# A change to a kernel

A Trainium2 kernel in raw Bass. Each change is traced through the code before it is run; then its result is given, and at the end why.

## The inputs

From the reference program:

~~~python
kernel_name = 'mk_hybrid_d1_jaxref_r8_fd46b3'
~~~

The reference program's inputs, by name, type and shape:

~~~text
L0_attn_a_X: float32 [1, 2048, 128]
L0_attn_a_Wq: float32 [4, 128, 128]
L0_attn_a_Wk: float32 [4, 128, 128]
L0_attn_a_Wv: float32 [4, 128, 128]
L0_attn_a_Wg: float32 [4, 128, 128]
L0_attn_a_Wo: float32 [4, 128, 128]
L0_attn_a_W1: float32 [4, 128, 256]
L0_attn_a_W2: float32 [4, 256, 128]
L0_attn_a_ln_scale: float32 [128]
L0_attn_a_ln_bias: float32 [128]
L0_attn_a_gn_scale: float32 [4, 128]
L0_attn_a_gn_bias: float32 [4, 128]
L0_attn_b_conv_w: float32 [128, 1, 4]
L0_attn_b_conv_b: float32 [128]
L0_attn_b_qk_w: float32 [256, 128]
L0_attn_b_v_w: float32 [256, 128]
L0_attn_b_g_w: float32 [256, 128]
L0_attn_b_g_b: float32 [256]
L0_attn_b_o_w: float32 [128, 256]
L0_attn_b_ln_g: float32 [128]
L0_attn_b_ln_b: float32 [128]
L0_attn_b_freqs: float32 [16, 16]
L0_attn_b_gamma: float32 [16, 1, 1]
L0_ffn_gate_w: float32 [8, 128]
L0_ffn_shared_gate: float32 [256, 128]
L0_ffn_shared_up: float32 [256, 128]
L0_ffn_shared_down: float32 [128, 256]
L0_ffn_r_gate: float32 [8, 256, 128]
L0_ffn_r_up: float32 [8, 256, 128]
L0_ffn_r_down: float32 [8, 128, 256]
~~~

## The kernel

This version passes the check below. Parts that the changes do not touch are left out, as marked.

~~~python
from contextlib import ExitStack
import numpy as np
import concourse.bass as bass
from concourse import mybir
ALU = mybir.AluOpType
ACT = mybir.ActivationFunctionType
AX = mybir.AxisListType
F32 = mybir.dt.float32
I32 = mybir.dt.int32
P = 128
T = 2048
NCH = T // P
D = 128
LAYERS, HEADS, DH, FA = 4, 8, 16, 256
QUARTER = HEADS // 2
GROUPS = NCH // 2
# ... lines 17 to 22 stand in the diff
STEP_SCALE = (3 / 8) ** 0.2
SEED_SCALE = -(STEP_SCALE / 2) ** (1 / 3)
SEED = float(0x5F3759DF) + float(np.log2(-SEED_SCALE)) * 2.0 ** 23 - 2.0 ** 31 + 30000.0
def routing_tables():
    earlier = (np.arange(P)[:, None] < np.arange(P)[None, :]).astype(np.float32)
    ones = np.ones((P, P), np.float32)
    rows = [EXPERTS - np.arange(EXPERTS), np.arange(TILES),
            (np.arange(EXPERTS * NCH) % NCH != 0)]
    return np.concatenate([earlier, ones] + [np.tile(r.astype(np.float32)[None], (P, 1)) for r in rows], 1)
def retention_tables():
    gam = (np.float32(1.0) - np.exp(np.linspace(np.log(1 / 32), np.log(1 / 64), HEADS))
           .astype(np.float32)).astype(np.float64)
    inv = (np.float32(1.0) / np.power(np.float32(10000.0), np.arange(0, DH, 2, dtype=np.float32)
                                      / np.float32(DH))).astype(np.float32)
    ang = (np.arange(T, dtype=np.float32)[:, None] * inv[None, :]).astype(np.float64)
    cos, sin = np.cos(ang), np.sin(ang)
    i = np.arange(T) % P
    up = gam[None, :] ** i[:, None]
    down = gam[None, :] ** (-i[:, None].astype(np.float64))
    ct = np.zeros((T, 2, HEADS, DH // 2, 2))
    st = np.zeros((T, 2, HEADS, DH // 2, 2))
# ... lines 44 to 47 left out
    rot = np.stack([ct.reshape(NCH, P, 256), st.reshape(NCH, P, 256)], 0)
    rot = np.ascontiguousarray(rot.transpose(2, 0, 1, 3)).astype(np.float32)
    head = np.arange(D) // DH
    hm = (head[:, None] % QUARTER == np.arange(QUARTER)[None, :]).astype(np.float32)
    block = (head[:, None] == head[None, :]).astype(np.float32)
    causal = (np.arange(P)[:, None] <= np.arange(P)[None, :]).astype(np.float32)
    dec = np.repeat((gam[head] ** P)[:, None], NCH, 1)
    dec[:, NCH - 1] = 0.0
    eye = np.eye(P, dtype=np.float32)
    small = np.concatenate([eye, causal, block, hm, dec, routing_tables()], 1).astype(np.float32)
    return rot, np.ascontiguousarray(small)
def wait(eng, sem, value):
    if isinstance(value, int) and value <= 0:
        return
    eng.wait_ge(sem, value)
def spread(ap, axis, n):
    shape = list(ap.shape)
    shape[axis] = n
    return ap.broadcast_to(shape)
def build(nc, a, outs):
    ctx = ExitStack()
    with ctx:
        def sb(name, shape, dt=F32):
            return ctx.enter_context(nc.sbuf_tensor(name, shape, dt))
        def sem(name):
            return ctx.enter_context(nc.semaphore(name))
        xin = sb("xin", [P, NCH, D])
        resid = sb("resid", [P, NCH, D])
        stats = sb("next_stats", [P, NCH, 6])
        small = sb("small", [P, 5 * P + QUARTER + NCH + EXPERTS + TILES + EXPERTS * NCH])
        eye, causal, block = small[:, 0:P], small[:, P:2 * P], small[:, 2 * P:3 * P]
        headmask = small[:, 3 * P:3 * P + QUARTER]
        decay = small[:, 3 * P + QUARTER:3 * P + QUARTER + NCH]
        banks = ctx.enter_context(nc.psum_tensor("banks", [P, 8, 512], F32))
        at = 3 * P + QUARTER + NCH
        route = {}
        for name, n in (("earlier", P), ("ones", P), ("rev", EXPERTS), ("tile_no", TILES),
                        ("restart", EXPERTS * NCH)):
            route[name] = small[:, at:at + n]
            at += n
        ffn_w = {
            "gate": sb("gate_sb", [P, EXPERTS]),
            "s_gu": sb("s_gu_sb", [P, 4, P]),
# ... lines 91 to 104 stand in the diff
              "o": sb("o_sb", [P, 2, D]), "g_b": sb("g_b_sb", [P, 2]), "conv_w": sb("conv_w_sb", [P, 4]),
              "conv_b": sb("conv_b_sb", [P, 1]), "ln_g": sb("ln_g_sb", [P, D]),
# ... lines 107 to 117 stand in the diff
    yield
    eng.wait_ge(chain, n)
    eng.tensor_tensor(tmp, y, y, ALU.mult).then_inc(chain, 1)
    yield
# ... lines 122 to 139 left out
    eng.scalar_tensor_tensor(out=out, in0=tmp, scalar=5 * STEP_SCALE ** 4, in1=y, op0=ALU.add,
                             op1=ALU.mult).then_inc(done, 1)
def rsqrt(*args):
    for _ in rsqrt_steps(*args):
# ... lines 144 to 150 stand in the diff
        def sb(name, shape, dt=F32):
            return ctx.enter_context(nc.sbuf_tensor(name, shape, dt))
        def sem(name):
            return ctx.enter_context(nc.semaphore(name))
# ... lines 155 to 162 left out
        stats = sb("stats", [P, 4, 6])
# ... lines 164 to 178 left out
        qk = sb("qk", [P, RING, 2, 2, D])
        qkT = sb("qkT", [P, RING, 2, 2, P])
        qexp = sb("qexp", [P, 2, 2, QUARTER, P])
        ve = sb("ve", [P, RING, 2, 4, 2, 2, DH])
        th = sb("th", [P, RING, 2, D])
        gate = sb("gate", [P, RING, 2, D])
        gs = sb("gs", [P, RING, 2, D])
        gb = sb("gb", [P, RING, 2, D])
# ... lines 187 to 189 left out
        yT = sb("yT", [P, 2, P])
        yc = sb("yc", [P, RING, 2, D])
        sq = sb("sq", [P, 2, D])
        gyT = sb("gyT", [P, 2, P])
# ... lines 194 to 205 stand in the diff
            "v_mean", "v_centred",
            "qkT_sb", "qexp_act", "att_raw", "yT_sb", "yc_sb", "sq_ready", "gyT_sb", "xzT_sb", "v_sb",
            "h_sb", "hT_sb",
            "rot_sum", "att_masked_rest", "gsb_ready",
# ... lines 210 to 215 left out
        def pair(t, g):
            p2 = (g & (GROUPS - 1)) * 2
            return t[:, bass.ds(p2, 2), :]
        def layer(g):
            return (g >> 3) & (LAYERS - 1)
        LAG = 7
        def run(step):
            def go(eng):
                for t in range(STEPS + LAG):
                    step(t, t % RING, lambda n: 0 <= t - n < STEPS)
            return go
        with nc.Block() as blk:
            @blk.sync
            def _(sp):
                x_by_chunk = a["X"].rearrange("b (c p) d -> p (b c) d", p=P)
                sp.dma_start(xin[:, 0:EARLY], x_by_chunk[:, 0:EARLY]).then_inc(s["loaded_early_x"], 16)
                sp.dma_start(small[:], a["small"]).then_inc(loaded_small, 16)
                for n, name in enumerate(("Wq", "Wk", "Wv", "Wg")):
                    sp.dma_start(wqkvg[:, 0, n, :], a[name][0]).then_inc(s["loaded_first"], 16)
                for at in range(EARLY, NCH, 4):
                    sp.dma_start(rot[:, :, at:at + 4], a["rot"][:, :, at:at + 4]).then_inc(s["loaded_w"], 16)
                for n, name in enumerate(("Wq", "Wk", "Wv", "Wg")):
                    sp.dma_start(wqkvg[:, 1:, n, :], a[name][1:].rearrange("l c d -> c l d")) \
                      .then_inc(s["loaded_w"], 16)
                sp.dma_start(wo[:], a["Wo"].rearrange("l c d -> c l d")).then_inc(s["loaded_w"], 16)
                sp.dma_start(w1[:], a["W1"].rearrange("l c f -> c l f")).then_inc(s["loaded_w"], 16)
                sp.dma_start(w2[:], a["W2"].rearrange("l (f c) d -> c l f d", c=P)).then_inc(s["loaded_w"], 16)
                sp.dma_start(ffn_w["gate"][:], a["gateT"]).then_inc(loaded_ffn, 16)
# ... lines 244 to 251 stand in the diff
                   .then_inc(s["loaded_first"], 16)
                act.dma_start(lnsb[:, 1:2], a["ln_bias"].rearrange("(c o) -> c o", o=1)) \
                   .then_inc(s["loaded_first"], 16)
                act.dma_start(xin[:, EARLY:], a["X"].rearrange("b (c p) d -> p (b c) d", p=P)[:, EARLY:]) \
                   .then_inc(loaded_x, 16)
                act.dma_start(rot[:, :, 0:EARLY], a["rot"][:, :, 0:EARLY]).then_inc(s["loaded_early_rot"], 16)
                for dst, name in ((gns, "gn_scale"), (gnb, "gn_bias")):
                    act.dma_start(dst[:], a[name].partition_broadcast(P)).then_inc(s["loaded_w"], 16)
                act.wait_ge(s["loaded_first"], 16 * N_FIRST)
                def raw_scores(g, c):
                    wait(act, s["y_ready"], 2 * g + c - 1)
                    wait(act, s["att_ready"], 2 * g + c + 1)
                    act.activation(att[:, c, HALF:HEADS], b_att[:, HALF:HEADS], ACT.Copy) \
                       .then_inc(s["att_raw"], 1)
                def step(t, u, on):
                    if on(4):
                        g, v = t - 4, (u - 4) % RING
                        wait(act, s["gyt_ready"], g - 3)
                        wait(act, s["ytok_ready"], g + 1)
                        act.activation(yc[:, v].rearrange("p a b -> p (a b)"), b_y[:, 0:256], ACT.Copy) \
                           .then_inc(s["yc_sb"], 1)
                    if on(2):
                        g, v = t - 2, (u - 2) % RING
                        wait(act, s["qkt_ready"], g + 1)
                        wait(act, s["y_ready"], 2 * g - 6)
                        act.activation(qkT[:, v].rearrange("p a b c -> p (a b c)"), b_t, ACT.Copy) \
                           .then_inc(s["qkT_sb"], 1)
                    if on(2):
                        g, v = t - 2, (u - 2) % RING
                        wait(act, s["qkT_sb"], g + 1)
                        wait(act, s["att_ready"], 2 * g - 2)
                        for hd in range(QUARTER):
                            ins = act.activation(qexp[:, v % 2, :, hd, :], qkT[:, v, 0], ACT.Copy,
                                                 scale=headmask[:, hd:hd + 1])
                        ins.then_inc(s["qexp_act"], 1)
                    if on(7):
# ... lines 288 to 290 left out
                        act.activation(hT[:].rearrange("p a b -> p (a b)"), b_t, ACT.Copy) \
# ... lines 292 to 304 left out
                    if on(3):
# ... lines 306 to 308 left out
                        act.activation(yT[:].rearrange("p a b -> p (a b)"), b_y[:, 0:256], ACT.Copy) \
                           .then_inc(s["yT_sb"], 1)
                    if on(5):
# ... lines 312 to 314 left out
                        act.activation(gyT[:].rearrange("p a b -> p (a b)"), b_xz[:, 0:256], ACT.Copy) \
                           .then_inc(s["gyT_sb"], 1)
                    if on(4):
                        g, v = t - 4, (u - 4) % RING
# ... lines 319 to 321 left out
                    if on(0):
# ... lines 323 to 326 left out
                        for c in range(2):
                            src = b_vg[:, 256 * c:256 * c + D].rearrange("p (q j d) -> p q j d", q=4, j=2)
                            dst = ve[:, v, c].rearrange("p q e j d -> p q (e j) d")[:, :, 0:4:3, :]
                            act.activation(dst, src, ACT.Copy)
# ... lines 331 to 339 left out
                           .then_inc(s["h_sb"], 1)
                run(step)(act)
            @blk.gpsimd
# ... lines 343 to 349 stand in the diff
                    pool.tensor_tensor(att[:, c, HALF:HEADS], att[:, c, HALF:HEADS],
# ... lines 351 to 356 stand in the diff
                        pool.wait_ge(s["loaded_w"], 16 * N_W)
                        pool.tensor_scalar(gns[:], gns[:], 0.5, None, ALU.mult).then_inc(s["halved"], 1)
                        pool.tensor_scalar(gnb[:], gnb[:], 0.5, None, ALU.mult).then_inc(s["halved"], 1)
                        pool.wait_ge(s["halved"], 2)
                    if on(2):
                        g, v = t - 2, (u - 2) % RING
                        wait(pool, s["gate_ready"], g + 1)
                        wait(pool, s["gy_ready"], g - 3)
                        for dst, tab in ((gs, gns), (gb, gnb)):
                            row = spread(tab[:, bass.ds(layer(g), 1), :], 1, 2)
                            ins = pool.tensor_tensor(dst[:, v], gate[:, v], row, ALU.mult)
                        ins.then_inc(s["gsb_ready"], 1)
                    if on(1):
                        g, v = t - 1, (u - 1) % RING
                        wait(pool, s["rot_ready"], g + 1)
                        wait(pool, s["kv_ready"], g - 3)
                        wait(pool, s["qkt_ready"], g - 3)
                        pool.tensor_tensor(qk[:, v].rearrange("p a b c -> p (a b c)"),
                                           cosq[:].rearrange("p a b -> p (a b)"),
                                           sinq[:].rearrange("p a b -> p (a b)"), ALU.add) \
                            .then_inc(s["rot_sum"], 1)
                    if on(2):
                        masked(t - 2, 0)
                run(step)(pool)
            @blk.tensor
            def _(pe):
                pe.wait_ge(s["loaded_first"], 16 * N_FIRST)
                pe.wait_ge(loaded_small, 16)
                pe.wait_ge(s["zeroed"], 2)
                def scores(g, v, c):
# ... lines 387 to 389 left out
                    for hh in range(2):
                        rows = slice(64 * hh, 64 * hh + 64)
                        ins = pe.matmul(b_att[:, 4 * hh:4 * hh + 4, :], qkT[rows, v, 1, c],
                                        qexp[rows, v % 2, c], start=True, stop=True)
# ... lines 394 to 410 left out
                def step(t, u, on):
                    w = (u - 3) % RING
                    if isinstance(t, int) and t == 5:
                        pe.wait_ge(s["loaded_w"], 16 * N_W)
# ... lines 415 to 424 left out
                    if on(7):
# ... lines 426 to 428 left out
                        for n in range(4):
                            ins = pe.transpose(b_t[:, n * P:n * P + P],
                                               h[:, n // 2, (n % 2) * P:(n % 2) * P + P], eye)
# ... lines 432 to 435 left out
                    if on(7):
# ... lines 437 to 443 left out
                        for c in range(2):
                            for f in range(2):
                                ins = pe.matmul(b_sum[:, c * P:c * P + P], hT[:, 2 * c + f],
                                                w2[:, bass.ds(layer(g), 1), f, :], start=(f == 0),
# ... lines 448 to 521 left out
            def _(dve):
# ... lines 523 to 539 left out
                def normalise_input(part, lo, hi):
                    dve.wait_ge(s["start_rs"], part + 1)
# ... lines 542 to 545 left out
                    dve.wait_ge(s["resid_init"], part + 1)
                def centre_values(part, lo, hi):
# ... lines 548 to 550 left out
                    dve.wait_ge(s["v_mean"], part + 1)
# ... lines 552 to 558 left out
                dve.wait_ge(s["loaded_early_x"], 16)
                input_statistics(0, 0, EARLY, 2)
                normalise_input(0, 0, EARLY)
                dve.wait_ge(s["zeroed"], 2)
                dve.wait_ge(s["loaded_first"], 16 * N_FIRST)
                centre_values(0, 0, 1)
                def masked(g, c):
                    wait(dve, s["y_ready"], 2 * g + c - 1)
                    wait(dve, s["att_ready"], 2 * g + c + 1)
                    dve.tensor_tensor(att[:, c, 0:HALF], b_att[:, 0:HALF],
                                      spread(causal.unsqueeze(1), 1, HALF), ALU.mult).then_inc(s["att_masked"], 1)
# ... lines 570 to 609 left out
                def step(t, u, on):
                    if isinstance(t, int) and t == 1:
                        dve.wait_ge(loaded_x, 16)
                        input_statistics(1, EARLY, NCH, 2 + 3 + RS_LINKS)
                        dve.wait_ge(loaded_small, 16)
                        dve.wait_ge(s["loaded_early_rot"], 16)
                    if isinstance(t, int) and t == EARLY // 2:
                        normalise_input(1, EARLY, NCH)
                        dve.wait_ge(s["loaded_w"], 16 * N_W)
# ... lines 619 to 640 left out
                    if on(6):
                        for c in range(2):
                            ins = dve.bn_stats(stats[:, 2 + c],
                                               resid[:, bass.ds(((t - 6) & 7) * 2 + c, 1), :])
# ... lines 645 to 652 left out
                    if hi > lo:
                        for n in range(lo, hi):
                            ins = dve.bn_aggr(mv[:, n], stats[:, n])
# ... lines 656 to 669 left out
                    if on(1):
                        next(newton)
                        gates(t - 1, (u - 1) % RING)
# ... lines 673 to 675 left out
                    if hi > lo:
                        wait(dve, s["xzt_ready"], t)
                        for n in range(lo, hi):
                            g = t if n < 2 else t - 6
                            ins = dve.tensor_scalar(xz[:, n], resid[:, bass.ds((g & 7) * 2 + n % 2, 1), :],
# ... lines 681 to 685 left out
                    if on(5):
                        g, yv = t - 5, yc[:, v5].rearrange("p c (a d) -> p (c a) d", d=DH)
                        dve.tensor_tensor(yv, yv, spread(rs[:, 4:20].unsqueeze(2), 2, DH), ALU.mult) \
# ... lines 689 to 705 left out
                    if isinstance(t, int) and t >= STEPS:
                        for g in ([GROUPS - LAG - 1] if t == STEPS else []) + [GROUPS - LAG + t - STEPS]:
                            dve.wait_ge(s["x_next"], STEPS - GROUPS + g + 1)
                            p2 = slice(2 * g, 2 * g + 2)
                            dve.tensor_tensor(xin[:, p2], xin[:, p2], resid[:, p2], ALU.add) \
                               .then_inc(s["joined"], 1)
                            dve.wait_ge(s["joined"], g + 1)
                            for c in range(2 * g, 2 * g + 2):
                                dve.bn_stats(out_stats[:, c], xin[:, c])
                run(step)(dve)
def ffn_semaphores(nc, ctx):
    names = ("ones_set", "aggr_done", "rs_chain", "rs_ready", "xn_ready", "xnT_psum",
             "xnT_ready", "logits_ready", "route_chain", "hot_ready", "ranks_ready", "slot_ready",
             "expert_ready", "top_ready", "score_tanh", "xs_ready", "gate_psum", "up_psum", "gate_silu", "hs_ready",
             "shared_ready", "shared_added", "scattered", "xt_psum", "xtT_ready",
             "gu_ready", "silr_ready", "hr_ready", "y_psum", "yt_ready",
# ... lines 722 to 736 stand in the diff
        def sb(name, shape, dt=F32):
            return ctx.enter_context(nc.sbuf_tensor(f"ffn{call}_{name}", shape, dt))
        mv = sb("mv", [P, NCH, 2])
        var, vy, vt, rs = (sb(n, [P, NCH]) for n in ("var", "vy", "vt", "rs"))
        xn = sb("xn", [P, NCH, D])
        xnT = sb("xnT", [P, NCH, P])
        top_logit = sb("top_logit", [P, NCH])
        tied = sb("tied", [P, NCH, EXPERTS])
        first = sb("first", [P, NCH])
        hot = sb("hot", [P, EXPERTS, NCH])
        upto = sb("upto", [P, EXPERTS, NCH])
        place = sb("place", [P, EXPERTS, NCH])
        ntiles, tiles_upto, tiles_before, all_one = (sb(n, [P, EXPERTS]) for n in
                                                     ("ntiles", "tiles_upto", "tiles_before", "all_one"))
        slot_f = sb("slot_f", [P, NCH])
        slot = sb("slot", [P, NCH], mybir.dt.uint32)
        past = sb("past", [P, TILES, EXPERTS])
# ... lines 754 to 772 stand in the diff
                    step(t, t % RING, t // RING, lambda lag: 0 <= t - lag < TILES)
            return go
        with nc.Block() as blk:
            @blk.sync
            def _(sp):
                if tables:
                    tables.load(sp)
# ... lines 780 to 790 stand in the diff
                        sp.wait_ge(s["added"], b + 1)
                        part = slice(BLK * b, BLK * b + BLK)
                        sp.dma_start(rows[:, part], x[:, part]).then_inc(s["out_stored"], 16)
                    sp.wait_ge(s["out_stored"], 16 * NCH // BLK)
            @blk.gpsimd
            def _(pool):
                pool.memset(all_one[:], 1.0).then_inc(s["ones_set"], 1)
# ... lines 798 to 824 stand in the diff
                    act.wait_ge(s["xnT_psum"], b + 1)
                    act.activation(xnT[:, 4 * b:4 * b + 4].rearrange("p a b -> p (a b)"), banks[:, b, :],
                                   ACT.Copy).then_inc(s["xnT_ready"], 1)
                act.wait_ge(s["top_ready"], 1)
                act.activation(score[:], top_logit[:], ACT.Tanh, scale=0.5).then_inc(s["score_tanh"], 1)
                for b in range(NCH // BLK):
                    act.wait_ge(s["gate_psum"], b + 1)
                    wait(act, s["hs_ready"], b)
# ... lines 833 to 839 stand in the diff
                        wait(act, s["gu_ready"], t - 1)
                        act.activation(xtT[:, v], banks[:, v, 0:P], ACT.Copy).then_inc(s["xtT_ready"], 1)
                    if on(1):
                        j, v = t - 1, (u + 1) % 2
                        wait(act, s["gu_ready"], j + 1)
# ... lines 845 to 861 stand in the diff
                        ins = pe.transpose(banks[:, b, (c % 4) * P:(c % 4) * P + P], xn[:, c], eye)
                    ins.then_inc(s["xnT_psum"], 1)
                def logits(b):
                    pe.wait_ge(s["xnT_ready"], b + 1)
                    for c in range(4 * b, 4 * b + 4):
                        ins = pe.matmul(banks[:, 4, c * EXPERTS:(c + 1) * EXPERTS], xnT[:, c], w["gate"][:],
                                        start=True, stop=True)
                    ins.then_inc(s["logits_ready"], 1)
                def shared_half(b, first, freed, done):
                    wait(pe, s[freed], b)
                    rhs = xnT[:, BLK * b:BLK * b + BLK].rearrange("p a b -> p (a b)")
# ... lines 873 to 888 left out
                def shared_down(b):
                    pe.wait_ge(s["hs_ready"], b + 1)
                    wait(pe, s["shared_added"], b)
                    for c in range(BLK):
# ... lines 893 to 898 left out
                pe.matmul(banks[:, 5, 0:P], route["earlier"], hot2, start=True, stop=True)
                pe.matmul(banks[:, 5, P:2 * P], route["ones"], hot2, start=True, stop=True) \
                  .then_inc(s["ranks_ready"], 1)
                shared_up(0)
                for b in range(NCH // BLK):
                    if b + 1 < NCH // BLK:
                        shared_gate(b + 1)
                        shared_up(b + 1)
                    shared_down(b)
                pe.wait_ge(s["shared_added"], NCH // BLK)
# ... lines 909 to 917 stand in the diff
                        wait(pe, s["wt_rest"], j + 1)
                        wait(pe, s["xtT_ready"], j + 1)
                        wait(pe, s["hr_ready"], j - 1)
                        for n in range(4):
                            ins = pe.matmul(banks[:, 2 + v, n * P:n * P + P],
                                            wt[:, (u - 1) % RING, n * P:n * P + P], xtT[:, v],
                                            start=True, stop=True)
                        ins.then_inc(s["gu_ready"], 1)
                    if on(2):
                        j, v = t - 2, u % 2
                        wait(pe, s["yt_ready"], j - 1)
                        wait(pe, s["hr_ready"], j + 1)
                        for f in range(2):
                            ins = pe.matmul(banks[:, 4 + v, 0:P], hr[:, v, f * P:f * P + P],
                                            wt[:, (u - 2) % RING, 2 * FE + f * D:2 * FE + f * D + D],
                                            start=(f == 0), stop=(f == 1))
                        ins.then_inc(s["y_psum"], 1)
                run(step)(pe)
            @blk.vector
            def _(dve):
                for c in range(NCH):
                    ins = dve.bn_aggr(mv[:, c], stats[:, c])
# ... lines 940 to 945 left out
                for c in range(NCH):
                    dve.tensor_scalar(xn[:, c], x[:, c], mv[:, c, 0:1], rs[:, c:c + 1],
# ... lines 948 to 953 left out
                if tables:
                    tables.angle(dve)
                rev = route["rev"]
                logits = banks[:, 4, 0:NCH * EXPERTS].rearrange("p (c e) -> p c e", e=EXPERTS)
# ... lines 958 to 960 left out
                link(dve.tensor_tensor(tied[:], logits, spread(top_logit[:].unsqueeze(2), 2, EXPERTS),
                                       ALU.is_equal))
                link(dve.tensor_tensor(tied[:], tied[:], spread(rev.unsqueeze(1), 1, NCH), ALU.mult))
                link(dve.tensor_reduce(first[:], tied[:], AX.X, ALU.max))
                dve.tensor_tensor(hot[:], spread(first[:].unsqueeze(1), 1, EXPERTS),
                                  spread(rev.unsqueeze(2), 2, NCH), ALU.is_equal).then_inc(s["hot_ready"], 1)
# ... lines 967 to 972 left out
                def shared_add(b):
                    dve.wait_ge(s["shared_ready"], b + 1)
                    part = x[:, BLK * b:BLK * b + BLK]
                    dve.tensor_tensor(part, part, banks[:, 6, :].rearrange("p (c d) -> p c d", c=BLK),
# ... lines 977 to 984 stand in the diff
                dve.wait_ge(s["ranks_ready"], 1)
                within, total = banks[:, 5, 0:P], banks[:, 5, P:2 * P]
                up2, pl2 = upto[:].rearrange("p e c -> p (e c)"), place[:].rearrange("p e c -> p (e c)")
                link(dve.tensor_tensor_scan(up2, route["restart"], total, 0.0, ALU.mult, ALU.add))
# ... lines 989 to 996 left out
                link(dve.scalar_tensor_tensor(out=place[:], in0=spread(tiles_before[:].unsqueeze(2), 2, NCH),
# ... lines 998 to 1000 left out
                dve.tensor_copy(slot[:], slot_f[:]).then_inc(s["slot_ready"], 1)
                for b in range(1, NCH // BLK):
                    scaled(b)
                shared_hidden(0)
                link(dve.tensor_tensor(past[:], spread(route["tile_no"].unsqueeze(2), 2, EXPERTS),
                                       spread(tiles_upto[:].unsqueeze(1), 1, TILES), ALU.is_ge))
                link(dve.tensor_reduce(expert_f[:], past[:], AX.X, ALU.add))
                dve.tensor_scalar(expert_of[:], expert_f[:], float(EXPERTS - 1), None, ALU.min) \
                   .then_inc(s["expert_ready"], 1)
                dve.wait_ge(s["expert_ready"], 1)
                for b in range(NCH // BLK):
                    if b + 1 < NCH // BLK:
                        shared_hidden(b + 1)
                        if tables and b == 0:
                            tables.last_decays(dve)
                        elif tables:
                            tables.whole_turns(dve, b - 1)
                    elif tables:
                        tables.whole_turns(dve, 2)
                    shared_add(b)
                def step(t, u, k, on):
# ... lines 1022 to 1028 stand in the diff
                        wait(dve, s["silr_ready"], j + 1)
                        wait(dve, s["y_psum"], j - 1)
                        dve.tensor_tensor(hr[:, v], silr[:, v], banks[:, 2 + v, FE:2 * FE], ALU.mult) \
                           .then_inc(s["hr_ready"], 1)
                    if on(2):
                        j, v, r = t - 2, u % 2, (u - 2) % RING
                        wait(dve, s["y_psum"], j + 1)
                        wait(dve, stored[r], j // RING * 16)
                        dve.tensor_copy(yt[:, r], banks[:, 4 + v, 0:P]).then_inc(s["yt_ready"], 1)
                run(step)(dve)
                if tables:
                    tables.inverse(dve)
# ... lines 1041 to 1047 stand in the diff
                        for c in range(BLK * b, BLK * b + BLK):
                            dve.bn_stats(stats[:, c], x[:, c])
def oscillator(nc, a, x, stats, eye, banks, w, tabs, ffn_sems):
    NB, W = 4, T // 4
# ... lines 1052 to 1054 left out
    ctx = ExitStack()
    with ctx:
        def sb(name, shape, dt=F32):
            return ctx.enter_context(nc.sbuf_tensor("osc_" + name, shape, dt))
# ... lines 1059 to 1061 left out
        xn = sb("xn", [P, NCH, D])
        xT = sb("xT", [P, 3 + T])
        xc = sb("xc", [P, T])
# ... lines 1065 to 1068 left out
        qT = sb("qT", [P, HALF, 1 + T])
# ... lines 1070 to 1075 left out
        one = sb("one", [P, W])
# ... lines 1077 to 1079 left out
        on = sb("on", [P, 2, 4, D])
        s = {n: ctx.enter_context(nc.semaphore(f"osc_{n}")) for n in (
            "edges", "aggr_done", "rs_chain", "rs_ready", "xn_ready", "xt_psum", "xT_ready",
# ... lines 1083 to 1086 left out
            "halved")}
        RL = RS_LINKS
        def affine(eng, b):
            eng.wait_ge(s["on_ready"], b + 1)
            row = lambda n: spread(w[n][:].unsqueeze(1), 1, 4)
# ... lines 1092 to 1094 left out
        with nc.Block() as blk:
            @blk.gpsimd
            def _(pool):
                pool.memset(xT[:, 0:3], 0.0).then_inc(s["edges"], 1)
                pool.memset(qT[:, :, 0:1], 0.0).then_inc(s["edges"], 1)
                pool.memset(one[:], 1.0).then_inc(s["edges"], 1)
                pool.tensor_scalar(w["g_b"][:], w["g_b"][:], 0.5, None, ALU.mult).then_inc(s["halved"], 1)
                for k in range(4):
                    pool.tensor_scalar(taps[:, k], eye, w["conv_w"][:, k:k + 1], None, ALU.mult) \
                        .then_inc(s["taps_ready"], 1)
                def keys(b):
                    pool.wait_ge(s["qT_ready"], b + 1)
                    wait(pool, s["sum_chain"], b - 1)
                    blk_t = slice(W * b, W * b + W)
# ... lines 1109 to 1122 left out
                clear_ffn_semaphores(pool, ffn_sems)
            @blk.scalar
            def _(act):
                act.wait_ge(s["edges"], 3)
                act.wait_ge(s["halved"], 1)
                def transposed(b):
                    act.wait_ge(s["xt_psum"], b + 1)
                    act.activation(xT[:, 3 + W * b:3 + W * b + W], banks[:, XT_BANKS[b], :], ACT.Copy) \
# ... lines 1131 to 1172 left out
            def _(pe):
# ... lines 1174 to 1183 left out
                def transposes(b):
# ... lines 1185 to 1187 left out
                    ins.then_inc(s["xt_psum"], 1)
# ... lines 1189 to 1260 left out
            def _(dve):
# ... lines 1262 to 1345 left out
                def add_out(b):
                    dve.wait_ge(s["affine"], 2 * b + 2)
                    part = x[:, 4 * b:4 * b + 4]
                    dve.tensor_tensor(part, part, on[:, b % 2], ALU.add).then_inc(s["out_ready"], 1)
# ... lines 1350 to 1367 left out
class OscillatorTables:
    def __init__(self, nc, a, tabs, weights, sem, scratch):
        self.nc, self.a, self.weights = nc, a, weights
        self.cos, self.dec, self.rdec = tabs["cos"], tabs["dec"], tabs["rdec"]
        def sb(name, shape):
            return scratch.enter_context(nc.sbuf_tensor(name, shape, F32))
        self.times, self.turns = sb("times", [P, T]), sb("turns", [P, 2, T])
        self.flat = sb("flat", [P, 256])
        self.rows = [nc.dram_tensor(f"power_rows{n}", (16, T), F32).ap() for n in range(2)]
        self.rows_out, self.flat_in, self.inverted, self.inverse_out, self.spread_in = (
            sem("tab_" + n) for n in ("rows_out", "flat_in", "inverted", "inverse_out", "spread_in"))
# ... lines 1379 to 1385 left out
    def load(self, sp):
# ... lines 1387 to 1397 left out
        for f in range(2):
            sp.dma_start(self.rows[0][8 * f:8 * f + 8, :], self.dec[0:P:DH, f, :]).then_inc(self.rows_out, 16)
        sp.wait_ge(self.rows_out, 32)
        sp.dma_start(self.flat[:], self.rows[0].rearrange("h (b t) -> (h b) t", t=256)) \
          .then_inc(self.flat_in, 16)
    def load_inverse(self, sp):
# ... lines 1404 to 1407 left out
        for f in range(2):
            for h in range(8):
                sp.dma_start(self.rdec[DH * h:DH * h + DH, f, :],
                             self.rows[1][8 * f + h, :].partition_broadcast(DH)).then_inc(self.spread_in, 16)
    LOADS = 12
    DOUBLINGS, BY_POOL = 11, 9
    def decays(self, pool):
# ... lines 1415 to 1417 left out
        pool.wait_ge(self.loaded, 16 * self.LOADS)
# ... lines 1419 to 1439 left out
    def angle(self, dve):
        cos = self.cos
        dve.wait_ge(self.loaded, 16 * self.LOADS)
        for f in range(2):
            self.link(dve, dve.tensor_scalar(cos[:, f], self.times[:], self.freqs[:, f:f + 1], None, ALU.mult))
    def whole_turns(self, dve, part):
        cos, turns = self.cos, self.turns
        if part == 0:
            self.link(dve, dve.tensor_scalar(turns[:], cos[:], float(np.pi / 2), 1 / (2 * np.pi), ALU.add,
                                             ALU.mult))
        elif part == 1:
# ... lines 1451 to 1472 left out
NAMES = ("X", "Wq", "Wk", "Wv", "Wg", "Wo", "W1", "W2", "ln_scale", "ln_bias", "gn_scale", "gn_bias")
def kernel(**inputs):
# ... lines 1475 to 1478 left out
    arrays = {n: np.ascontiguousarray(inputs["L0_attn_a_" + n]) for n in NAMES}
    arrays["rot"], arrays["small"] = retention_tables()
    arrays["gateT"] = np.ascontiguousarray(inputs["L0_ffn_gate_w"].T)
    sh = [np.asarray(inputs["L0_ffn_shared_" + n]) for n in ("gate", "up", "down")]
    ro = [np.asarray(inputs["L0_ffn_r_" + n]) for n in ("gate", "up", "down")]
    arrays["s_gu"] = np.ascontiguousarray(np.concatenate([sh[0], sh[1]], 0).T).reshape(D, 4, P)
    arrays["s_down"] = np.ascontiguousarray(sh[2].T.reshape(2, P, D).transpose(1, 0, 2))
    up = np.concatenate([ro[0], ro[1]], 1).transpose(2, 0, 1)
    down = ro[2].transpose(0, 2, 1).reshape(EXPERTS, 2, P, D).transpose(2, 0, 1, 3)
    arrays["routed"] = np.ascontiguousarray(np.concatenate([up, down.reshape(P, EXPERTS, 2 * D)], 2))
    b = {n: inputs["L0_attn_b_" + n] for n in ("qk_w", "v_w", "g_w", "g_b", "o_w", "conv_w", "conv_b",
                                               "ln_g", "ln_b", "freqs", "gamma")}
    arrays["o_qk"] = np.ascontiguousarray(b["qk_w"].T)
    arrays["o_v"] = np.ascontiguousarray(b["v_w"].T).reshape(D, 2, P)
    arrays["o_g"] = np.ascontiguousarray(b["g_w"].T).reshape(D, 2, P)
    arrays["o_o"] = np.ascontiguousarray(b["o_w"].T.reshape(2, P, D).transpose(1, 0, 2))
    arrays["o_conv_w"] = np.ascontiguousarray(b["conv_w"].reshape(D, 4))
    arrays["o_g_b"] = np.ascontiguousarray(b["g_b"].reshape(2, P).T)
    for n in ("conv_b", "ln_g", "ln_b"):
# ... lines 1498 to 1503 stand in the diff
    out = nc.dram_tensor("out", (1, T, D), F32, kind="ExternalOutput").ap()
    build(nc, aps, out)
    r = run_bass_kernel_spmd(nc, [{"in_" + n: v for n, v in arrays.items()}], core_ids=[0])
    return r.results[0]["out"]
~~~

## The check

Each version is built for the chip and then run in the instruction-level simulator with its race detector on. The run must end, and the outputs must be finite and agree with the reference within bounds. A version can fail by a data race, a semaphore race, a deadlock, NaN or inf, wrong values, a read of memory that it has not written, or a refusal by the build. The simulator fills memory that was never written with NaN and refuses most reads of bytes that still belong to an earlier tile.

## Change 1, to the kernel above

~~~diff
--- before.py
+++ after.py
@@ -17,6 +17,8 @@
 STEPS = LAYERS * GROUPS
 EPS = 1e-5
 RING = 4
+ROW = D + 1
+XT_RING = 8
 EXPERTS, FE = 8, 256
 TILES = NCH + EXPERTS
 ROUND = 12582912.0
@@ -91,14 +93,15 @@
             "s_down": sb("s_down_sb", [P, 2, D]),
             "routed": sb("routed_sb", [P, EXPERTS, 2 * FE + 2 * D]),
         }
-        rows_in = nc.dram_tensor("rows_in", (TILES * P, D), F32).ap()
-        rows_out = nc.dram_tensor("rows_out", (TILES * P, D), F32).ap()
+        token_ids = sb("token_ids", [P, NCH + 1], I32)
+        rows_in = [nc.dram_tensor(f"rows_in{n}", (TILES * P, ROW), F32).ap() for n in range(2)]
+        rows_back = nc.dram_tensor("rows_back", (T + P, D), F32).ap()
         ffn_sems = ffn_semaphores(nc, ctx)
         loaded_x = sem("loaded_x")
         loaded_small = sem("loaded_small")
         loaded_ffn = sem("loaded_ffn")
         retention(nc, a, xin, resid, stats, (eye, causal, block, headmask, decay), small, banks,
-                  loaded_x, loaded_small, ffn_w, rows_in, loaded_ffn)
+                  loaded_x, loaded_small, ffn_w, rows_in, token_ids, loaded_ffn)
         tabs = {"cos": sb("cos_tab", [P, 2, T]), "dec": sb("dec_tab", [P, 2, T]),
                 "rdec": sb("rdec_tab", [P, 2, T])}
         ow = {"qk": sb("qk_sb", [P, 256]), "v": sb("v_sb", [P, 2, P]), "g": sb("g_sb", [P, 2, P]),
@@ -107,11 +110,11 @@
               "ln_b": sb("ln_b_sb", [P, D])}
         with ExitStack() as scratch:
             tables = OscillatorTables(nc, a, tabs, ow, sem, scratch)
-            ffn(nc, 0, xin, stats, ffn_w, rows_in, rows_out, eye, route, banks, loaded_ffn, ffn_sems,
-                tables, None)
+            ffn(nc, 0, xin, stats, ffn_w, rows_in, rows_back, token_ids, eye, route, banks, loaded_ffn,
+                ffn_sems, tables, None)
         oscillator(nc, a, xin, stats, eye, banks, ow, tabs, ffn_sems)
-        ffn(nc, 1, xin, stats, ffn_w, rows_in, rows_out, eye, route, banks, loaded_ffn, ffn_sems,
-            None, outs)
+        ffn(nc, 1, xin, stats, ffn_w, rows_in, rows_back, token_ids, eye, route, banks, loaded_ffn,
+            ffn_sems, None, outs)
 def rsqrt_steps(eng, v, y, tmp, chain, count, done, out):
     n = count + 1
     eng.tensor_scalar(y.bitcast(I32), v.bitcast(I32), -0.5, SEED, ALU.mult, ALU.add).then_inc(chain, 1)
@@ -144,7 +147,7 @@
         pass
 RS_LINKS = 7
 def retention(nc, a, xin, resid, out_stats, consts, small, banks, loaded_x, loaded_small, ffn_w, rows_in,
-              loaded_ffn):
+              token_ids, loaded_ffn):
     eye, causal, block, headmask, decay = consts
     ctx = ExitStack()
     with ctx:
@@ -194,12 +197,12 @@
         h = sb("h", [P, 2, FA])
         hT = sb("hT", [P, 4, P])
         vmean = sb("vmean", [P, LAYERS, HEADS])
-        zero_rows = sb("zero_rows", [P, TILES, D])
+        zero_rows = sb("zero_rows", [P, TILES, ROW])
         b_qk, b_vg = banks[:, 0, :], banks[:, 1, :]
         b_att = banks[:, 2:4, :].rearrange("p b (h n) -> p (b h) n", n=P)
         b_y, b_sum, b_xz, b_t = banks[:, 4, :], banks[:, 5, :], banks[:, 6, :], banks[:, 7, :]
         s = {n: sem(n) for n in (
-            "loaded_early_x", "loaded_early_rot", "loaded_first", "loaded_w", "zeroed", "halved",
+            "loaded_early_x", "loaded_early_rot", "loaded_first", "loaded_w", "loaded_ids", "zeroed", "halved",
             "start_chain", "start_rs", "resid_init",
             "qk_ready", "vg_ready", "qkt_ready", "att_ready", "kv_ready", "y_ready", "ytok_ready",
             "gyt_ready", "wo_ready", "xzt_ready", "w1_ready", "ht_ready", "w2_ready",
@@ -244,8 +247,11 @@
                 sp.dma_start(ffn_w["s_gu"][:], a["s_gu"]).then_inc(loaded_ffn, 16)
                 sp.dma_start(ffn_w["s_down"][:], a["s_down"]).then_inc(loaded_ffn, 16)
                 sp.dma_start(ffn_w["routed"][:], a["routed"]).then_inc(loaded_ffn, 16)
-                sp.wait_ge(s["zeroed"], 3)
-                sp.dma_start(rows_in.rearrange("(j p) d -> p j d", p=P), zero_rows[:]).then_inc(loaded_ffn, 16)
+                sp.dma_start(token_ids[:], a["token_ids"]).then_inc(s["loaded_ids"], 16)
+                sp.wait_ge(s["zeroed"], 4)
+                for rows in rows_in:
+                    sp.dma_start(rows.rearrange("(j p) d -> p j d", p=P), zero_rows[:]) \
+                      .then_inc(loaded_ffn, 16)
             @blk.scalar
             def _(act):
                 act.dma_start(lnsb[:, 0:1], a["ln_scale"].rearrange("(c o) -> c o", o=1)) \
@@ -343,7 +349,7 @@
             def _(pool):
                 pool.memset(ve[:], 0.0).then_inc(s["zeroed"], 1)
                 pool.memset(state[:], 0.0).then_inc(s["zeroed"], 1)
-                pool.memset(zero_rows[:], 0.0).then_inc(s["zeroed"], 1)
+                pool.memset(zero_rows[:, :, 0:D], 0.0).then_inc(s["zeroed"], 1)
                 pool.wait_ge(loaded_small, 16)
                 def masked(g, c):
                     wait(pool, s["att_raw"], 2 * g + c + 1)
@@ -351,6 +357,11 @@
                                        spread(causal.unsqueeze(1), 1, HALF), ALU.mult) \
                         .then_inc(s["att_masked_rest"], 1)
                 def step(t, u, on):
+                    if t == 4:
+                        pool.wait_ge(s["loaded_ids"], 16)
+                        pool.tensor_copy(zero_rows[:, :, D:ROW].bitcast(I32),
+                                         spread(token_ids[:, NCH:NCH + 1].unsqueeze(1), 1, TILES)) \
+                            .then_inc(s["zeroed"], 1)
                     if on(3):
                         masked(t - 3, 1)
                     if isinstance(t, int) and t == 2:
@@ -722,15 +733,17 @@
              "added", "out_stored", "wt_ready", "wt_rest")
     one = {n: ctx.enter_context(nc.semaphore("ffn_" + n)) for n in names}
     ring = {n: [ctx.enter_context(nc.semaphore(f"ffn_{n}{r}")) for r in range(RING)]
-            for n in ("x_loaded", "stored", "gathered")}
+            for n in ("stored", "gathered")}
+    ring["x_loaded"] = [ctx.enter_context(nc.semaphore(f"ffn_x_loaded{r}")) for r in range(XT_RING)]
     return {"one": one, **ring}
 def clear_ffn_semaphores(pool, sems):
     for name, one in sems["one"].items():
         if name != "scattered":
             pool.sem_clear(one)
-    for one in sems["x_loaded"] + sems["stored"]:
+    for one in sems["x_loaded"] + sems["stored"] + sems["gathered"]:
         pool.sem_clear(one)
-def ffn(nc, call, x, stats, w, rows_in, rows_out, eye, route, banks, loaded_ffn, sems, tables, outs):
+def ffn(nc, call, x, stats, w, rows_in, rows_back, token_ids, eye, route, banks, loaded_ffn, sems, tables,
+        outs):
     BLK = 4
     ctx = ExitStack()
     with ctx:
@@ -754,19 +767,20 @@
         expert_f = sb("expert_f", [P, TILES])
         expert_of = sb("expert_of", [P, TILES], I32)
         score = sb("score", [P, NCH])
-        xs = sb("xs", [P, NCH, D])
+        xs = sb("xs", [P, NCH, ROW])
         sil = sb("sil", [P, 2, 512])
         hs = sb("hs", [P, 2, 2, 512])
         s, x_loaded, stored, gathered = (sems[n] for n in ("one", "x_loaded", "stored", "gathered"))
-        xt = sb("xt", [P, RING, D])
+        xt = sb("xt", [P, XT_RING, ROW])
         xtT = sb("xtT", [P, 2, P])
         wt = sb("wt", [P, RING, 2 * FE + 2 * D])
         silr = sb("silr", [P, 2, FE])
         hr = sb("hr", [P, 2, FE])
         yt = sb("yt", [P, RING, D])
         yg = sb("yg", [P, NCH, D])
-        POOL_COLS = 320
-        LAG = 3
+        ACT_COLS = 512
+        LAG = 2
+        LOADS = 6
         def run(step):
             def go(eng):
                 for t in range(TILES + LAG):
@@ -780,11 +794,19 @@
                 sp.wait_ge(s["scattered"], 16 * NCH * (call + 1))
                 def step(t, u, k, on):
                     if on(0):
-                        wait(sp, s["xt_psum"], t - RING + 1)
-                        sp.dma_start(xt[:, u], rows_in[t * P:t * P + P, :]).then_inc(x_loaded[u], 16)
+                        v = t % XT_RING
+                        if t >= XT_RING:
+                            sp.wait_ge(stored[u], (t - XT_RING) // RING * 16 + 16)
+                        sp.dma_start(xt[:, v], rows_in[call][t * P:t * P + P, :]).then_inc(x_loaded[v], 16)
                 run(step)(sp)
                 if tables:
                     tables.load_inverse(sp)
+                for r in range(RING):
+                    sp.wait_ge(stored[r], 16 * TILES // RING)
+                by_chunk = rows_back[0:T].rearrange("(c p) d -> p c d", p=P)
+                for b in range(NCH // BLK):
+                    part = slice(BLK * b, BLK * b + BLK)
+                    sp.dma_start(yg[:, part], by_chunk[:, part]).then_inc(gathered[b], 16)
                 if outs is not None:
                     rows = outs.rearrange("b (c p) d -> p (b c) d", p=P)
                     for b in range(NCH // BLK):
@@ -798,27 +820,18 @@
                 if tables:
                     tables.decays(pool)
                 pool.wait_ge(s["slot_ready"], 1)
-                pool.wait_ge(loaded_ffn, 16 * 5)
+                pool.wait_ge(loaded_ffn, 16 * LOADS)
                 for c in range(NCH):
                     pool.wait_ge(s["xs_ready"], c // BLK + 1)
                     pool.indirect_dma_start(
-                        rows_in, bass.IndirectOffsetOnAxis(ap=slot[:, c:c + 1], axis=0),
+                        rows_in[call], bass.IndirectOffsetOnAxis(ap=slot[:, c:c + 1], axis=0),
                         xs[:, c], None).then_inc(s["scattered"], 16)
-                pool.wait_ge(s["expert_ready"], 1)
-                def step(t, u, k, on):
-                    if on(0):
-                        e = pool.value_load(expert_of[0:1, t:t + 1], min_val=0, max_val=EXPERTS - 1)
-                        wait(pool, s["y_psum"], t - RING + 1)
-                        part = w["routed"][:, bass.ds(e, 1), 0:POOL_COLS]
-                        pool.tensor_copy(wt[:, u, 0:POOL_COLS], part) \
-                            .then_inc(s["wt_ready"], 1)
-                run(step)(pool)
-                for r in range(RING):
-                    pool.wait_ge(stored[r], 16 * TILES // RING)
-                for c in range(NCH):
+                for j in range(TILES):
+                    pool.wait_ge(s["yt_ready"], j + 1)
+                    token = xt[:, j % XT_RING, D:ROW].bitcast(mybir.dt.uint32)
                     pool.indirect_dma_start(
-                        yg[:, c], None, rows_out,
-                        bass.IndirectOffsetOnAxis(ap=slot[:, c:c + 1], axis=0)).then_inc(gathered[c // BLK], 16)
+                        rows_back, bass.IndirectOffsetOnAxis(ap=token, axis=0),
+                        yt[:, j % RING], None).then_inc(stored[j % RING], 16)
             @blk.scalar
             def _(act):
                 for b in range(NCH // 4):
@@ -833,7 +846,13 @@
                     act.activation(sil[:].rearrange("p a b -> p (a b)"),
                                    banks[:, 0:2, :].rearrange("p a b -> p (a b)"), ACT.Silu) \
                        .then_inc(s["gate_silu"], 1)
+                act.wait_ge(s["expert_ready"], 1)
                 def step(t, u, k, on):
+                    if on(0):
+                        e = act.value_load(expert_of[0:1, t:t + 1], min_val=0, max_val=EXPERTS - 1)
+                        wait(act, s["y_psum"], t - RING + 1)
+                        act.activation(wt[:, u, 0:ACT_COLS], w["routed"][:, bass.ds(e, 1), 0:ACT_COLS],
+                                       ACT.Copy).then_inc(s["wt_ready"], 1)
                     if on(0):
                         v = u % 2
                         act.wait_ge(s["xt_psum"], t + 1)
@@ -845,17 +864,12 @@
                         wait(act, s["hr_ready"], j - 1)
                         act.activation(silr[:, v], banks[:, 2 + v, 0:FE], ACT.Silu) \
                            .then_inc(s["silr_ready"], 1)
-                    if on(3):
-                        j = t - 3
-                        wait(act, s["yt_ready"], j + 1)
-                        act.dma_start(rows_out[j * P:j * P + P, :], yt[:, j % RING]) \
-                           .then_inc(stored[j % RING], 16)
                 run(step)(act)
                 if tables:
                     tables.sine(act)
             @blk.tensor
             def _(pe):
-                pe.wait_ge(loaded_ffn, 16 * 5)
+                pe.wait_ge(loaded_ffn, 16 * LOADS)
                 def transposes(b):
                     for c in range(4 * b, 4 * b + 4):
                         pe.wait_ge(s["xn_ready"], c + 1)
@@ -909,9 +923,9 @@
                 def step(t, u, k, on):
                     if on(0):
                         v = u % 2
-                        wait(pe, x_loaded[u], k * 16 + 16)
+                        wait(pe, x_loaded[t % XT_RING], t // XT_RING * 16 + 16)
                         wait(pe, s["xtT_ready"], t - 1)
-                        pe.transpose(banks[:, v, 0:P], xt[:, u], eye).then_inc(s["xt_psum"], 1)
+                        pe.transpose(banks[:, v, 0:P], xt[:, t % XT_RING, 0:D], eye).then_inc(s["xt_psum"], 1)
                     if on(1):
                         j, v = t - 1, (u + 1) % 2
                         wait(pe, s["wt_ready"], j + 1)
@@ -977,8 +991,9 @@
                                       ALU.add).then_inc(s["shared_added"], 1)
                 def scaled(b):
                     part = slice(BLK * b, BLK * b + BLK)
-                    dve.tensor_tensor(xs[:, part], xn[:, part], spread(score[:, part].unsqueeze(2), 2, D),
+                    dve.tensor_tensor(xs[:, part, 0:D], xn[:, part], spread(score[:, part].unsqueeze(2), 2, D),
                                       ALU.mult).then_inc(s["xs_ready"], 1)
+                dve.tensor_copy(xs[:, :, D:ROW].bitcast(I32), token_ids[:, 0:NCH].unsqueeze(2))
                 dve.wait_ge(s["score_tanh"], 1)
                 link(dve.tensor_scalar(score[:], score[:], 0.5, 0.5, ALU.mult, ALU.add))
                 scaled(0)
@@ -1022,7 +1037,7 @@
                     if on(0):
                         e = dve.value_load(expert_of[0:1, t:t + 1], min_val=0, max_val=EXPERTS - 1)
                         wait(dve, s["y_psum"], t - RING + 1)
-                        dve.tensor_copy(wt[:, u, POOL_COLS:], w["routed"][:, bass.ds(e, 1), POOL_COLS:]) \
+                        dve.tensor_copy(wt[:, u, ACT_COLS:], w["routed"][:, bass.ds(e, 1), ACT_COLS:]) \
                            .then_inc(s["wt_rest"], 1)
                     if on(1):
                         j, v = t - 1, (u + 1) % 2
@@ -1041,7 +1056,7 @@
                     tables.finish(dve)
                 for b in range(NCH // BLK):
                     part = slice(BLK * b, BLK * b + BLK)
-                    dve.wait_ge(gathered[b], 16 * BLK * (call + 1))
+                    dve.wait_ge(gathered[b], 16)
                     dve.tensor_tensor(x[:, part], x[:, part], yg[:, part], ALU.add).then_inc(s["added"], 1)
                     if call == 0:
                         dve.wait_ge(s["added"], b + 1)
@@ -1498,6 +1513,7 @@
         arrays["o_" + n] = b[n]
     arrays["freqs"] = np.ascontiguousarray(b["freqs"].reshape(2, P).T)
     arrays["gamma"] = np.ascontiguousarray(np.repeat(b["gamma"].reshape(-1), DH).reshape(2, P).T)
+    arrays["token_ids"] = np.arange(T + P, dtype=np.int32).reshape(NCH + 1, P).T.copy()
     arrays["times"] = np.arange(T, dtype=np.float32)
     aps = {n: nc.dram_tensor("in_" + n, v.shape, mybir.dt.from_np(v.dtype), kind="ExternalInput").ap()
            for n, v in arrays.items()}
~~~

### Trace

1. The diff, in order.
 - Constants: `ROW = D + 1` (129) and `XT_RING = 8`.
 - `build`: adds `token_ids` [P,17] I32; `rows_in` becomes two DRAM tensors (3072,129); `rows_back` is (2176,128).
 - Calls and signatures pass the new names.
 - Retention: `zero_rows` is [P,24,129]; adds semaphore `loaded_ids`; SP loads the ids, waits `zeroed` 4, and fills both `rows_in`.
 - Pool: the memset covers columns 0:D, and a copy of ids into column D is added at t == 4.
 - FFN semaphores: `x_loaded` has 8 entries, `gathered` has 4 and is now cleared.
 - FFN buffers: `xs` [P,16,129], `xt` [P,8,129], `ACT_COLS` 512, `LAG` 2, `LOADS` 6.
 - SP: new `xt` reuse wait, and plain loads of `yg`.
 - Pool: the weight copy and the gather go, and 24 scatters into `rows_back` come.
 - ACT: takes the weight copy and drops the stores.
 - PE: `xt` indices and load count.
 - DVE: id column of `xs`, column split, `gathered` wait.
 - Host: `token_ids` array.

2. Host ids. `np.arange(2176).reshape(17, 128).T` gives [128,17], entry [p,c] = 128c+p. Column 16 is 2048+p. The largest index is 2175, and `rows_back` has 2176 rows, so it is in bounds.

3. `zeroed`. Increments on Pool are ve, state, the memset, then the copy: 4. SP starts the id load before `wait_ge(s["zeroed"], 4)`, so Pool's wait on `loaded_ids` can be met. PE and DVE wait for 2, and the first two increments are still ve and state. The copy's output is [P,24,1] and its source spreads to [P,24,1], both int32 in SBUF and legal on Pool. Values to 2175 are exact in fp32. Columns 0:D and D together cover every byte of `zero_rows` before SP reads it.

4. `loaded_ffn`. The increments are gate, s_gu, s_down, routed and two fills: 6 × 16 = 96 = 16 × `LOADS`. ACT now reads `routed` with no wait of its own on this semaphore. It waits `expert_ready`, which comes from DVE after `ranks_ready`, which comes from PE after its `loaded_ffn` wait. That is covered.

5. Id column of `xs`. Nothing increments on the DVE copy. `scaled(0)` follows on the same queue, after a wait on `score_tanh` and a linked op, and it carries `xs_ready`; VectorE is a strict FIFO. Pool scatters after `xs_ready`. `token_ids` landed before Pool passed t == 4 in an earlier Block. The id column is never an arithmetic operand as fp32: PE transposes only `xt[:, t % XT_RING, 0:D]`. Ids viewed as floats would be tiny subnormals, not NaN.

6. Slot reuse in `xt`. Load t = 8 uses slot 0 and waits `stored[0]` >= 16, which is scatter 0. t = 13 uses slot 5 and waits `stored[1]` >= (5//4)*16+16 = 32: scatters 1 and 5. t = 23 waits `stored[3]` >= 15//4*16+16 = 64, which is scatter 15. Scatter j follows `yt_ready`, hence y, gate/up and the transpose, so PE has finished with the slot. PE's wait is `t // 8 * 16 + 16`: 16, 32, 48 in slot 7 for t = 7, 15, 23. Loads t and t+8 on one semaphore are ordered through `stored`.

7. Can two scatters share a `stored` entry in flight? DVE waits `stored[r]` >= j // 4 * 16 before it writes `yt` for j, and Pool issues scatter j only after that `yt_ready`. Scatter j-4 is therefore complete, which protects the count and the `yt` bytes alike. The final count is 24/4 × 16 = 96, matching SP's `16 * TILES // RING`.

8. Cycle check. At step t, ACT waits `y_psum` t-3, which PE issues in step t-2. It then waits `xt_psum` t+1, and PE's transpose comes before PE's need for ACT's copy t. `wt_ready` for j = t-1 was given in ACT's previous step. SP's load t needs scatter t-8, thus DVE step t-6. DVE's `yt` wait for j needs scatter j-4. Every edge points backward. `LAG` 2 gives t up to 25, and on(2) reaches j = 23.

9. Weight copy. ACT writes `wt` columns 0:512 and DVE writes 512:1024, disjoint and complete. PE's gate/up matmul reads 0:512 and its down matmul reads 512 up; both waits remain. Slot reuse at t waits for y of t-4. The operand `w["routed"][:, bass.ds(e, 1), 0:ACT_COLS]` is [P,1,512] against [P,512]. Both walk 512 contiguous elements, SBUF to SBUF, with the same extra unit dimension as the DVE copy. A stricter shape test for activation is a remaining uncertainty.

10. `gathered` and clearing. Each entry gets one 16 per call and DVE waits 16. Call 0's DVE waits on all four before its Block ends, and the clear runs in the oscillator's Block. `scattered` is kept and waited at 16·NCH·(call+1). `rows_in[1]` is a fresh tensor, so call 1's padding rows still hold ids 2048+p. Call 0's reads of `rows_back` are complete before call 1 writes it.

11. Coverage of `rows_back`. All 2048 tokens occupy unique slots, so rows 0:2048 are all written before SP's four loads. Within one scatter, padding at partition p targets 2048+p, which is unique.

12. Between scatters: can two write one row? Adjacent padded tiles, such as the unused tail tiles, both target 2048+p. Pool issues j+1 on `yt_ready` without waiting for j, and the Trainium skill's DMA page (Two DMAs through the same engine are not ordered) gives no order between them. The values are outputs of zero rows, all 0, and nothing reads rows 2048 and up, so no result depends on this. Whether it is reported depends on how data-dependent destinations are tracked. The 16 unordered scatters into one `rows_in` are accepted, though their rows are distinct. This stays open as a risk.

13. Space in FFN call 0, bytes per partition. Common tensors with ids: 55988. Tables: 49152. Oscillator weights: 5148. Scratch times, turns, flat: 25600. FFN locals: 76640, with `xt` 4128 and `xs` 8256. The sum is 212528. The Trainium skill's SBUF page gives about 208 KiB usable, so about 300 bytes are left. Lines 1379 to 1385 could add small tensors such as freqs and gamma. The total fits on the printed lines, narrowly.

14. Weighing. Counts, slots and indices agree. The riskiest new access is the scatter into `rows_back`: real rows are disjoint and SP's four `stored` waits close the read. The shared trash rows are the one unordered pair, followed by tight space. The forecast leans to a pass, with a race report as the main alternative.

Verdict before the run: it passes the check (chance of passing: 66 in 100).

### Result

The version failed with a data race.

~~~text
RaceCondition: Single-core race (core 0)
WRITE(rows_back) without proper synchronization with prior op WRITE(rows_back) that updates ffn_stored1 to 16, but this WRITE only waited on ffn_stored1 >= 0. Both are SDMA packets (numbered per (queue, engine) ring, over the whole run, in the order their producers registered them): prior is packet #17 on SWDGE queue 0 (qPoolDynamic) engine 14; current is packet #19 on SWDGE queue 0 (qPoolDynamic) engine 14: same ring (engine 14), but no packet from #17 up to (not including) #19 carries DMB or WB, and a bit on the later packet itself orders nothing before it. Remedy: DMB or WB on the earlier p [cut]
Prior Instruction I-7498 :  PL DMACopy out=[dt.float32@rows_back_set:[[128, 2176], [1, 128]]] in=[dt.float32@ffn0_yt_set+128:[[512, 128], [1, 128]], dt.uint32@ffn0_xt_set+257:[[1032, 128], [1, 1]], R[Pool_last_index_7496]] queue=qPoolDynamic mode=Copy oob_is_err=True cce_op=AluOpType.bypass single_packet=False ant_dge_precooked=False  update:S[ffn_stored1]+=16
Current Instruction I-7506 :  PL DMACopy out=[dt.float32@rows_back_set:[[128, 2176], [1, 128]]] in=[dt.float32@ffn0_yt_set+384:[[512, 128], [1, 128]], dt.uint32@ffn0_xt_set+515:[[1032, 128], [1, 1]], R[Pool_last_index_7504]] queue=qPoolDynamic mode=Copy oob_is_err=True cce_op=AluOpType.bypass single_packet=False ant_dge_precooked=False  update:S[ffn_stored3]+=16
~~~

## Trying a fix

Step 12 found this. Prior I-7498 (packet #17, `xt` offset 257) is scatter 1; current I-7506 (#19, offset 515) is scatter 3: engine 14, nothing between them ordering writes to shared rows 2048+p. The remedy text is cut. Each tile needs its own padding rows; serializing scatters would order harmless writes.

~~~diff
--- before.py
+++ after.py
@@ -96,5 +96,5 @@
         token_ids = sb("token_ids", [P, NCH + 1], I32)
         rows_in = [nc.dram_tensor(f"rows_in{n}", (TILES * P, ROW), F32).ap() for n in range(2)]
-        rows_back = nc.dram_tensor("rows_back", (T + P, D), F32).ap()
+        rows_back = nc.dram_tensor("rows_back", (T + TILES * P, D), F32).ap()
         ffn_sems = ffn_semaphores(nc, ctx)
         loaded_x = sem("loaded_x")
@@ -249,5 +249,5 @@
                 sp.dma_start(ffn_w["routed"][:], a["routed"]).then_inc(loaded_ffn, 16)
                 sp.dma_start(token_ids[:], a["token_ids"]).then_inc(s["loaded_ids"], 16)
-                sp.wait_ge(s["zeroed"], 4)
+                sp.wait_ge(s["zeroed"], 5)
                 for rows in rows_in:
                     sp.dma_start(rows.rearrange("(j p) d -> p j d", p=P), zero_rows[:]) \
@@ -360,7 +360,8 @@
                     if t == 4:
                         pool.wait_ge(s["loaded_ids"], 16)
-                        pool.tensor_copy(zero_rows[:, :, D:ROW].bitcast(I32),
-                                         spread(token_ids[:, NCH:NCH + 1].unsqueeze(1), 1, TILES)) \
-                            .then_inc(s["zeroed"], 1)
+                        for lo, n in ((0, NCH), (NCH, EXPERTS)):
+                            pool.tensor_scalar(zero_rows[:, lo:lo + n, D:ROW].bitcast(I32),
+                                               token_ids[:, 0:n].unsqueeze(2), float(T + lo * P), None,
+                                               ALU.add).then_inc(s["zeroed"], 1)
                     if on(3):
                         masked(t - 3, 1)
~~~

Tile j's padding at partition p now goes to row 2048 + 128j + p, at most 5119 of 5120, so all scatters in a call have disjoint destinations. `zeroed` reaches 5 and SBUF does not grow. The sums are exact in fp32. The main new risk is an int32 `tensor_scalar` on Pool; a later hidden race is the other. A pass is likelier. Chance of passing: 80 in 100.

The patched version failed with a semaphore race.

~~~text
SemaphoreRace: Pool (I-12149) drains, which waits for semaphore $134 ffn_stored0 to reach 192, the software DGE's count for the DMAs it queued on it, but the semaphore is at 96 after being decremented or cleared without a dma_reset: on hardware Pool is still waiting (dma_reset the semaphore before clearing it).
~~~

### A second try, on top of the first

The `rows_back` race is no longer reported; a fault it hid now shows. Pool's drain I-12149 expects $134 `ffn_stored0` at 192, but it stands at 96. Change 1 moved the increments of `stored` from ACT's stores to Pool's `indirect_dma_start`. Each entry gains 24 / 4 × 16 = 96 per call, 192 over two, yet `clear_ffn_semaphores` still zeroes `sems["stored"]` between the calls, so the software DGE's count is never met. All four entries share this. `scattered`, also raised by Pool's DMAs, is already exempt and waited cumulatively. A repair must leave `stored` uncleared and raise its three waits by 96 in call 1: SP's reuse wait, SP's final wait and DVE's `yt` wait. `gathered` is now raised by SP and stays cleared.

~~~diff
--- before.py
+++ after.py
@@ -742,5 +742,5 @@
         if name != "scattered":
             pool.sem_clear(one)
-    for one in sems["x_loaded"] + sems["stored"] + sems["gathered"]:
+    for one in sems["x_loaded"] + sems["gathered"]:
         pool.sem_clear(one)
 def ffn(nc, call, x, stats, w, rows_in, rows_back, token_ids, eye, route, banks, loaded_ffn, sems, tables,
@@ -798,5 +798,5 @@
                         v = t % XT_RING
                         if t >= XT_RING:
-                            sp.wait_ge(stored[u], (t - XT_RING) // RING * 16 + 16)
+                            sp.wait_ge(stored[u], call * 16 * TILES // RING + (t - XT_RING) // RING * 16 + 16)
                         sp.dma_start(xt[:, v], rows_in[call][t * P:t * P + P, :]).then_inc(x_loaded[v], 16)
                 run(step)(sp)
@@ -804,5 +804,5 @@
                     tables.load_inverse(sp)
                 for r in range(RING):
-                    sp.wait_ge(stored[r], 16 * TILES // RING)
+                    sp.wait_ge(stored[r], 16 * TILES // RING * (call + 1))
                 by_chunk = rows_back[0:T].rearrange("(c p) d -> p c d", p=P)
                 for b in range(NCH // BLK):
@@ -1050,5 +1050,5 @@
                         j, v, r = t - 2, u % 2, (u - 2) % RING
                         wait(dve, s["y_psum"], j + 1)
-                        wait(dve, stored[r], j // RING * 16)
+                        wait(dve, stored[r], call * 16 * TILES // RING + j // RING * 16)
                         dve.tensor_copy(yt[:, r], banks[:, 4 + v, 0:P]).then_inc(s["yt_ready"], 1)
                 run(step)(dve)
~~~

Each `stored` entry now climbs to 96 and then 192, which is what the drain expects. In call 1 the three waits start from 96, so slot reuse and the final loads keep their order. The risk is a left-out line that also waits on `stored`, or wrong values, since no values comparison has been shown yet. Every printed use is adjusted, so a pass is likely. Chance of passing: 88 in 100.

The patched version passed the check.

The run confirms both repairs together under the check; the first was also run alone and met the second fault, the second was not run alone, and no chip was used. The patch cures both faults for the check, with no extra order and the scatter kept. Column 16 of `token_ids` and its host ids are now unread and could go. Clearing was not ruled out, as "must leave `stored` uncleared" claims: the message offers "dma_reset the semaphore before clearing it". Nor does each tile need its own padding rows: by step 7 scatter j-4 is complete before scatter j is issued, so rows shared only by tiles at least four apart would do (not run).

## Why change 1 failed

Two writes to one DRAM row need an order between them or distinct rows; packets on one ring give writes none. That comes from the first message, and the Trainium skill's DMA page agrees. Before the change, each store had its own rows, `rows_out[j * P:j * P + P, :]`.

The second rule is the second message's: a semaphore raised by Pool's DMAs keeps the software DGE's count, so a plain clear breaks it. Before, the clear list held no such semaphore.

By the code the shared rows received only zeros, and `by_chunk` reads only `rows_back[0:T]`, so the unordered writes would not harm a chip's result. No chip run shows this.

On a chip. Only the checker objects to the unordered writes of zeros to the shared rows; by the code and the pages no harm to the result on a chip follows from them (not run). The cleared `stored` is another matter: by the second message Pool is still waiting on hardware.

The trace in hindsight. Step 12 found the pair, "both target 2048+p" with no order between them, then let the harmless value and doubt about the checker's tracking decide. Two unordered writes to one row are a race, whatever is written.

It took the unused tail tiles as its example and never counted. There are 3072-2048 = 1024 padding slots. Each partition has 24 tiles, and keeping shared rows at least four tiles apart allows at most 6 paddings per partition, 768 in all. So an unordered pair exists under any routing. Its own remark that the 16 unordered scatters into one `rows_in` are accepted, with distinct rows, pointed to tracking by actual row.

Step 10 followed `gathered` but not `stored`, which had changed its issuing engine and was still cleared. The old list left out exactly the two that Pool's DMAs raised, `scattered` and `gathered`, and the second run shows that this matters.

Step 9's range 512:1024 is wrong: `2 * FE + 2 * D` is 768, so DVE writes 512:768, and the split is still complete. Step 13 carries the same slip: its 212528 bytes count `routed` and `wt` at 1024 columns. With 768 the sum is 200240, which leaves about 12,600 bytes on the printed lines, not about 300. The failing version built and ran as far as the race, so space was no fault, and the patched version adds no SBUF.

To carry over. When a change scatters padding rows to shared trash rows, count how many padding slots map to each row and how many scatters can be in flight. Two unordered writes to one row fail this check even when both write zeros and nobody reads them. When a DMA moves to Pool's queue, look for every clear of its semaphore too.
